# A change to a kernel

A Trainium2 kernel in Tile. Each change is traced through the code before it is run; then its result is given, and at the end why.

## The inputs

From the reference program:

~~~python
kernel_name = 'mk_perceiver_d2_seqx_r4_b8f390'
~~~

The reference program's inputs, by name, type and shape:

~~~text
x: float32 [16, 64, 256]
ctx_1024: float32 [16, 1601, 256]
mask_BxS_ik1: int32 [16, 64]
L0_xattn_Wq: float32 [256, 256]
L0_xattn_bq: float32 [256]
L0_xattn_Wk: float32 [256, 256]
L0_xattn_bk: float32 [256]
L0_xattn_Wv: float32 [256, 256]
L0_xattn_bv: float32 [256]
L0_xattn_Wfc: float32 [256, 256]
L0_xattn_bfc: float32 [256]
L0_attn_W_DQ: float32 [128, 16]
L0_attn_W_UQ: float32 [16, 128]
L0_attn_W_DKV: float32 [256, 16]
L0_attn_W_UKV: float32 [32, 256]
L0_attn_W_QR: float32 [64, 16]
L0_attn_W_KR: float32 [64, 16]
L0_attn_W_O: float32 [16, 16]
L0_attn_q_norm_w: float32 [16]
L0_attn_k_norm_w: float32 [16]
L0_ffn_tile_sigs: float32 [8, 32]
L0_ffn_W: float32 [8, 256, 256]
L0_ffn_b: float32 [8, 256]
L1_xattn_Wq: float32 [256, 256]
L1_xattn_bq: float32 [256]
L1_xattn_Wk: float32 [256, 256]
L1_xattn_bk: float32 [256]
L1_xattn_Wv: float32 [256, 256]
L1_xattn_bv: float32 [256]
L1_attn_W_in: float32 [2056, 256]
L1_attn_conv_w: float32 [512, 1, 4]
L1_attn_conv_b: float32 [512]
L1_attn_A_log: float32 [8, 64]
L1_attn_D: float32 [8]
L1_attn_dt_bias: float32 [8]
L1_attn_W_out: float32 [256, 512]
L1_ffn_gate_w: float32 [64, 256]
L1_ffn_gate_bias: float32 [64]
L1_ffn_We_gate: float32 [64, 256, 128]
L1_ffn_We_up: float32 [64, 256, 128]
L1_ffn_We_down: float32 [64, 128, 256]
L1_ffn_Ws_gate: float32 [256, 128]
L1_ffn_Ws_up: float32 [256, 128]
L1_ffn_Ws_down: float32 [128, 256]
~~~

## The kernel

This version passes the check below. Parts that the changes do not touch are left out, as marked.

~~~python
import math
from contextlib import ExitStack
import numpy as np
import concourse.bass as bass
import concourse.tile as tile
from concourse import mybir
from concourse._compat import with_exitstack
F32 = mybir.dt.float32
I32 = mybir.dt.int32
U32 = mybir.dt.uint32
AF = mybir.ActivationFunctionType
ALU = mybir.AluOpType
AX = mybir.AxisListType
PSUM = bass.MemoryType.PSUM
P = 128
B, S, D = 16, 64, 256
NTOK = B * S
NG = NTOK // P
SK = 1601
KC = 12
KMAIN = KC * P
KREM = SK - KMAIN
H, HD = 16, 16
NT_FFN = 8
# ... lines 25 to 27 left out
E, F, TOPK = 64, 128, 8
# ... lines 29 to 34 left out
_COLS = {}
def _layout(parts):
    at = 0
    for name, width in parts:
        _COLS[name] = (at, width)
        at += width
    return at
NCONST = _layout(
# ... lines 43 to 49 stand in the diff
        ("rev", 8),
        ("pe", 128),
        ("nsel", 2),
        ("kmat", (NL + 1) * 128),
        ("lvl", NL * 64),
        ("before", 128),
        ("ones", 128),
        ("base", 64),
    ]
)
NCONST1 = _COLS["kmat"][0]
def _constants():
    c = np.zeros((P, NCONST), np.float32)
    def put(name, a):
        at, width = _COLS[name]
        c[: a.shape[0], at : at + width] = a.reshape(a.shape[0], width)
# ... lines 66 to 72 stand in the diff
    put("tri", np.broadcast_to((g[None, :] < g[:, None])[None], (P, 8, 8)))
    put("rev", np.broadcast_to((8 - g)[None], (P, 8)))
    pos = np.arange(S, dtype=np.float32)[:, None]
    div = np.exp(np.arange(0, 32, 2, dtype=np.float32) * np.float32(-math.log(10000.0) / 32))
    ang = (pos * div).astype(np.float32)
    pe = np.zeros((S, 32), np.float32)
    pe[:, 0::2] = np.sin(ang)
    pe[:, 1::2] = np.cos(ang)
    put("pe", np.concatenate([pe.T, pe.T], axis=1))
    km = np.zeros((P, NL + 1, P), np.float32)
    lv = np.zeros((P, NL, 64), np.float32)
    for lev in range(NL):
# ... lines 85 to 91 left out
        right = np.array([t for t in range(P) if t % (2 * h) >= h])
        lv[:, lev, :] = (i[:, None] // (2 * h) == right[None, :] // (2 * h)) & (i[:, None] % (2 * h) < h)
    km[:, NL, :] = np.eye(P)
    put("kmat", km)
    put("lvl", lv)
    put("before", (i[:, None] < i[None, :]))
    put("ones", np.ones((P, P)))
    put("base", np.broadcast_to(NOSLOT - CAP * np.arange(E)[None, :], (P, E)))
    put("nsel", (i[:, None] // 64 == np.arange(2)[None, :]))
    return c
def _bc(ap, axis, n):
    v = ap.unsqueeze(axis)
    shape = list(v.shape)
    shape[axis] = n
    return v.to_broadcast(shape)
@with_exitstack
def perceiver_kernel(ctx: ExitStack, tc: tile.TileContext, a: dict, consts: bass.AP, out: bass.AP):
    nc = tc.nc
    V, A, G, T = nc.vector, nc.scalar, nc.gpsimd, nc.tensor
    cst = ctx.enter_context(tc.tile_pool(name="cst", bufs=1))
    small = ctx.enter_context(tc.tile_pool(name="small", bufs=4))
    work = ctx.enter_context(tc.tile_pool(name="work", bufs=2))
    ct = cst.tile([P, NCONST1], F32, name="ct")
    nc.sync.dma_start(out=ct, in_=consts[:, 0:NCONST1])
    def const(name, rows=P):
        at, width = _COLS[name]
        return ct[:rows, at : at + width]
    def const2(name):
        at, width = _COLS[name]
        return ct2[:, at - NCONST1 : at - NCONST1 + width]
    ident = const("ident")
    dram = ctx.enter_context(tc.tile_pool(name="dram", bufs=1, space=bass.MemoryType.DRAM))
    xbuf = dram.tile([NSLOT, D], F32, name="xbuf")
    ybuf = dram.tile([NSLOT, D], F32, name="ybuf")
    x = cst.tile([P, NG, D], F32, name="x")
    nc.scalar.dma_start(out=x, in_=a["x"].rearrange("b s d -> (b s) d").rearrange("(g p) d -> p g d", p=P))
    neghalf = cst.tile([P, 32], F32, name="neghalf")
    G.memset(neghalf, -0.5)
    ones = cst.tile([1, P], F32, name="ones")
    G.memset(ones, 1.0)
    zero = cst.tile([P, P], F32, name="zero")
    G.memset(zero, 0.0)
    xbuf0 = xbuf.rearrange("(p n) (c d) -> p (n c) d", p=P, c=2)
    def clear(lo, hi):
        nc.sync.dma_start(out=xbuf0[:, 2 * lo : 2 * hi, :], in_=_bc(zero, 1, 2 * (hi - lo)))
    flip = [0]
    def evac(dst, src):
        flip[0] ^= 1
        if flip[0]:
            V.tensor_copy(dst, src)
        else:
            A.copy(dst, src)
    def layernorm(src, name, xn=None):
        st = small.tile([P, 6], F32, tag="ln_st", name=f"st_{name}")
        V.bn_stats(st, src)
        mv = small.tile([P, 2], F32, tag="ln_mv", name=f"mv_{name}")
        V.bn_aggr(mv, st)
        ve = small.tile([P, 1], F32, tag="ln_ve", name=f"ve_{name}")
        V.tensor_scalar(ve, mv[:, 1:2], 1e-5, None, ALU.add)
        rs = small.tile([P, 1], F32, tag="ln_rs", name=f"rs_{name}")
        G.tensor_tensor(rs, ve, neghalf[:, 0:1], ALU.pow)
        if xn is None:
            xn = work.tile([P, D], F32, tag="xn", name=f"xn_{name}")
        V.tensor_scalar(xn, src, mv[:, 0:1], rs, ALU.subtract, ALU.mult)
        return xn
    def normed_T(src, name, pool, dst=None):
        xn = layernorm(src, name)
        ps = pool.tile([P, 2, P], F32, tag="t", name=f"psx_{name}")
        for c in range(2):
            T.transpose(ps[:, c, :], xn[:, c * P : (c + 1) * P], ident)
        if dst is None:
# ... lines 163 to 197 stand in the diff
        def add_rows(name, src):
            n = src.shape[0]
            nc.scalar.dma_start(out=rows[at[0] : at[0] + n, :], in_=src)
            where[name] = at[0]
            at[0] += n
        for name in ("L0_xattn_bq", "L0_xattn_bk", "L0_xattn_bv", "L1_xattn_bq", "L1_xattn_bk", "L1_attn_conv_b"):
            add_rows(name, a[name].rearrange("(r p) -> r p", p=P))
        add_rows("L1_attn_A_log", a["L1_attn_A_log"].rearrange("(r n) s -> r (n s)", n=2))
        for name in ("L0_attn_q_norm_w", "L0_attn_k_norm_w"):
            src = a[name]
            nc.scalar.dma_start(
                out=rows[at[0] : at[0] + 1, :].rearrange("r (h d) -> r h d", d=HD),
                in_=_bc(src.unsqueeze(0), 1, 8),
            )
            where[name] = at[0]
            at[0] += 1
        nrow = at[0]
        ps = pst([P, 28], "ps_rows")
        T.transpose(ps[:, 0:nrow], rows[0:nrow, :], ident[0:nrow, 0:nrow])
        cols = cst.tile([P, 28], F32, name="cols")
        V.tensor_copy(cols[:, 0:nrow], ps[:, 0:nrow])
        def col(name, j=0, n=1):
            return cols[:, where[name] + j : where[name] + j + n]
        mi = stg.tile([NG, P], I32, tag="mi", bufs=1, name="mi")
        nc.scalar.dma_start(out=mi, in_=a["mask_BxS_ik1"].rearrange("b s -> (b s)").rearrange("(g p) -> g p", p=P))
        mf = stg.tile([NG, P], F32, tag="mf", bufs=1, name="mf")
        V.tensor_scalar(mf, mi, 0.0, None, ALU.not_equal)
        ps = pst([P, NG], "ps_mask")
        T.transpose(ps, mf, ident[0:NG, 0:NG])
        scl0 = cst.tile([P, NG], F32, name="scl0")
        V.tensor_scalar(scl0, ps, 1.0 / 16.0, None, ALU.mult)
        scl1 = cst.tile([P, NG], F32, name="scl1")
        G.memset(scl1, 1.0 / 16.0)
        def load_w(name, pool=stg, tag="wl"):
            t = pool.tile([P, 2, D], F32, tag=tag, name=f"w_{name}")
# ... lines 233 to 239 stand in the diff
                    T.transpose(pt[:, r, :], w[:, r, c * P : (c + 1) * P], ident)
                evac(o[:, c, :], pt.rearrange("p r k -> p (r k)"))
            return o
        def product(lhs, rhs, name):
            o = w1.tile([P, 2, D], F32, tag=f"pr_{name}", name=f"pr_{name}")
            pm = psm([P, 2, D], f"pspr_{name}")
            for c in range(2):
                for k in range(2):
                    T.matmul(pm[:, c, :], lhsT=lhs[:, k, c * P : (c + 1) * P], rhs=rhs[:, k, :], start=k == 0, stop=k == 1)
            evac(o, pm)
            return o
        def vecs(lhs, rhs_cols, name):
            o = w1.tile([P, 2], F32, tag=f"vc_{name}", name=f"vc_{name}")
            pm = psm([P, 2], f"psvc_{name}")
# ... lines 254 to 257 left out
            return o
        def dot_all(u, v, name):
            o = w1.tile([P, 1], F32, tag=f"dt_{name}", name=f"dt_{name}")
            ub = stg.tile([P, 2, P], F32, tag="ub", bufs=1, name=f"ub_{name}")
            V.tensor_copy(ub, _bc(u, 2, P))
            pm = psm([P, 1], f"psdt_{name}")
            for k in range(2):
# ... lines 265 to 279 stand in the diff
        for k in range(2):
            T.matmul(pm, lhsT=bvb[:, k, :], rhs=wfT[:, k, :], start=k == 0, stop=False)
# ... lines 282 to 374 stand in the diff
            bd = const("bd")
            dq = stg.tile([P, HD], F32, tag="dq", bufs=1, name="dq")
            nc.scalar.dma_start(out=dq, in_=a["L0_attn_W_DQ"])
            uq = stg.tile([HD, P], F32, tag="uq", bufs=1, name="uq")
            nc.scalar.dma_start(out=uq, in_=a["L0_attn_W_UQ"])
            dkv = stg.tile([P, 2, HD], F32, tag="dkv", bufs=1, name="dkv")
            nc.scalar.dma_start(out=dkv, in_=a["L0_attn_W_DKV"].rearrange("(c p) d -> p c d", p=P))
            ukv = stg.tile([2 * HD, 2 * P], F32, tag="ukv", bufs=1, name="ukv")
            nc.scalar.dma_start(out=ukv, in_=a["L0_attn_W_UKV"])
            qr = stg.tile([64, HD], F32, tag="qr", bufs=1, name="qr")
            nc.scalar.dma_start(out=qr, in_=a["L0_attn_W_QR"])
            kr = stg.tile([64, HD], F32, tag="kr", bufs=1, name="kr")
# ... lines 387 to 392 stand in the diff
                T.transpose(pt[:, 16 + 32 * c : 48 + 32 * c], ukv[:, c * P : (c + 1) * P], ident[0:32, 0:32])
            T.transpose(pt[0:HD, 80:96], wo, ident[0:16, 0:16])
            ut = stg.tile([P, 80], F32, tag="ut", bufs=1, name="ut")
            V.tensor_copy(ut, pt[:, 0:80])
# ... lines 397 to 403 stand in the diff
            T.matmul(pm, lhsT=rep(dq, P, HD, "dq"), rhs=rep(ut[:, 0:16], P, HD, "uq"), start=True, stop=True)
            V.tensor_tensor(wqk[:, 0, :], pm, bd, ALU.mult)
            pm = psm([P, P], "ps_bdk")
# ... lines 407 to 522 stand in the diff
            V.scalar_tensor_tensor(sgn, sg, 0.0, pos, ALU.is_lt, ALU.subtract, reverse1=True)
            pt = pst([32, NT_FFN], "ps_sg")
# ... lines 525 to 530 stand in the diff
            V.reduce_max(mx, pm, AX.X)
            key = stg.tile([P, NT_FFN], F32, tag="rkey", bufs=1, name="rkey")
            V.scalar_tensor_tensor(key, pm, mx, const("rev"), ALU.is_ge, ALU.mult)
            km = stg.tile([P, 1], F32, tag="rkm", bufs=1, name="rkm")
# ... lines 535 to 546 stand in the diff
            V.tensor_copy(fb, pm)
            sel = stg.tile([NT_FFN, NT_FFN, P], F32, tag="sel", bufs=1, name="sel")
            V.tensor_copy(sel, _bc(ident[0:NT_FFN, 0:NT_FFN], 2, P))
            ohb = w1.tile([P, NT_FFN, P], F32, name="ohb")
            for half in range(2):
                pm = psm([P, 4, P], f"ps_ohb{half}")
# ... lines 553 to 558 stand in the diff
                nc.sync.dma_start(out=wl, in_=a["L0_ffn_W"][t].rearrange("(c p) d -> p c d", p=P))
                for c in range(2):
                    pt = pst([P, 2, P], f"ps_fw_{t}_{c}")
# ... lines 562 to 578 stand in the diff
                            py,
                            lhsT=xm[:, t, c, :],
                            rhs=fw[:, 2 * h + t, c, :],
# ... lines 582 to 603 stand in the diff
    rt = ctx.enter_context(tc.tile_pool(name="rt", bufs=1))
    rts = ctx.enter_context(tc.tile_pool(name="rts", bufs=2))
    loaded = []
    def load_expert(e):
        wg = ring.tile([P, 2, F], F32, tag="wg", name=f"ewg_{e}")
        wu = ring.tile([P, 2, F], F32, tag="wu", name=f"ewu_{e}")
# ... lines 610 to 614 left out
        loaded.append((e, wg, wu, wd))
    xtok = rt.tile([P, NG, DI], F32, name="xtok")
    xr = xtok[:, :, 0:D]
    xnTm = rt.tile([P, 2, NTOK], F32, name="xnTm")
    wt = rt.tile([P, NG, E], F32, name="wt")
    key = rt.tile([P, NG, E], F32, name="key")
    k8 = rt.tile([P, NG, TOPK], F32, name="k8")
    idx = rt.tile([P, NG, TOPK], I32, name="idx")
    seen = rt.tile([P, E], F32, name="seen")
    most = rt.tile([P, 1], I32, name="most")
# ... lines 625 to 628 left out
    def load_route(psp):
        nc.scalar.dma_start(out=gw, in_=a["L1_ffn_gate_w"])
        nc.scalar.dma_start(out=gb, in_=a["L1_ffn_gate_bias"].partition_broadcast(P))
        pt = psp.tile([P, 2, E], F32, tag="t", name="ps_gw")
        for c in range(2):
            T.transpose(pt[:, c, :], gw[:, c * P : (c + 1) * P], ident[0:E, 0:E])
        V.tensor_copy(gwT, pt)
    def route(g, ps_t, ps_m):
        def tmp(shape, name):
            return rts.tile(shape, F32, tag=name, name=f"{name}_{g}")
        tk = slice(g * P, (g + 1) * P)
        layernorm(x[:, g, :], f"mo{g}", xr[:, g, :])
        pt = ps_t.tile([P, 2, P], F32, tag="t", name=f"psx_mo{g}")
        for c in range(2):
            T.transpose(pt[:, c, :], xr[:, g, c * P : (c + 1) * P], ident)
        evac(xnTm[:, :, tk], pt)
        pl = ps_m.tile([P, E], F32, tag="m", name=f"ps_logit_{g}")
# ... lines 646 to 648 left out
        A.activation(sig, pl, AF.Exp, scale=-1.0)
        V.tensor_scalar(sig, sig, 1.0, None, ALU.add)
        V.reciprocal(sig, sig)
        sc = tmp([P, E], "sc")
        V.tensor_tensor(sc, sig, gb, ALU.add)
        scg = sc.rearrange("p (g k) -> p g k", k=8)
        hi, lo, n = scg, None, 4
        while n:
# ... lines 657 to 659 left out
            if lo is not None:
# ... lines 661 to 665 left out
        more, same = tmp([P, 8, 8], "more"), tmp([P, 8, 8], "same")
# ... lines 667 to 684 left out
        T.matmul(pp, lhsT=const2("before"), rhs=sel, start=True, stop=g == 0)
# ... lines 686 to 721 left out
    with ExitStack() as p2:
        ps_t = p2.enter_context(tc.tile_pool(name="ps_t2", bufs=2, space=PSUM))
        ps_m = p2.enter_context(tc.tile_pool(name="ps_m2", bufs=2, space=PSUM))
        ps_g = p2.enter_context(tc.tile_pool(name="ps_g2", bufs=2, space=PSUM))
        w2 = p2.enter_context(tc.tile_pool(name="w2", bufs=1))
        setup = p2.enter_context(ExitStack())
        wrk = setup.enter_context(tc.tile_pool(name="wrk2", bufs=2))
# ... lines 729 to 756 left out
        xnT = xnTm
# ... lines 758 to 767 left out
        pt = ps_t.tile([P, 2, NH], F32, tag="t", name="ps_wdt")
# ... lines 769 to 790 left out
            xs_ = wrk.tile([P, NTOK], F32, tag="xs", name=f"xs_{j}")
# ... lines 792 to 798 left out
        wrk = p2.enter_context(tc.tile_pool(name="wrk3", bufs=2))
# ... lines 800 to 832 left out
        po = sp("po")
# ... lines 834 to 849 left out
        for g in range(NG):
# ... lines 851 to 875 left out
            cT = wrk.tile([P, 4 * P], F32, tag="cT2", name=f"cT_{g}")
# ... lines 877 to 948 left out
        py = ps_y.tile([P, 2, D], F32, tag="y", name=f"ps_sy_{q}")
# ... lines 950 to 952 left out
    xs = {}
# ... lines 954 to 958 left out
        xs[e] = xg
    xTs, hTs = {}, {}
    def turn(e):
        pt = ps_x.tile([P, 2, CAP], F32, tag="x", name=f"ps_xT_{e}")
        for c in range(2):
            for s in range(NBLK):
                T.transpose(pt[:, c, s * BLK : (s + 1) * BLK], xs[e][:, s, c * P : (c + 1) * P], ident[0:BLK, 0:BLK])
        xT = hid.tile([P, 2, CAP], F32, tag="xT", name=f"xT_{e}")
        V.tensor_copy(xT, pt)
        xTs[e] = xT
    def up(e):
        _, wg, wu, _ = loaded[e + 1]
# ... lines 971 to 981 left out
        py = ps_y.tile([BLK, NBLK, D], F32, tag="y", name=f"ps_ey_{e}")
# ... lines 983 to 1076 left out
~~~

## The check

Each version is built for the chip and then run in the instruction-level simulator with its race detector on. The run must end, and the outputs must be finite and agree with the reference within bounds. A version can fail by a data race, a semaphore race, a deadlock, NaN or inf, wrong values, a read of memory that it has not written, or a refusal by the build. The simulator fills memory that was never written with NaN and refuses most reads of bytes that still belong to an earlier tile. Tile gives a tile its slot at its first write; tiles of one tag take their slots in the order in which the code first writes them, while other ready work may be reordered; a deadlock over slots is found when the kernel is built. The race detector takes semaphore waits and drains, with what follows from them, as order. Queue order serves between TensorE's matmuls and transposes, except in the row-tile case below; on another engine it does not order a compute instruction's write after an earlier compute instruction's read, whatever the distance. It also counts as data races, when nothing orders them, two engines on one PSUM bank and 32-partition quadrant, reads included; two matmuls from different row tiles of one tiling mode into one bank and quadrant; and two Pool instructions in which different Q7 cores both read or both write the same 16 partitions, the cores being counted from each operand's start partition. A wait on an engine's compute instruction covers its earlier compute instructions. Most reads of SBUF or PSUM bytes last written under another tensor's name are refused, padding included.

## Change 1, to the kernel above

~~~diff
--- before.py
+++ after.py
@@ -43,7 +43,7 @@
     [
         ("ident", 128),
         ("bd", 128),
-        ("hmask", 8),
+        ("hmask", 2),
         ("vmask", 128),
         ("causal", 64),
         ("tri", 64),
@@ -66,7 +66,7 @@
     i = np.arange(P)
     put("ident", np.eye(P))
     put("bd", (i[:, None] // HD == i[None, :] // HD))
-    put("hmask", (i[:, None] // HD == np.arange(8)[None, :]))
+    put("hmask", (i[:, None] // HD % 2 == np.arange(2)[None, :]))
     put("vmask", (i[:, None] // 64 == (i[None, :] // HD) % 2))
     put("causal", np.where(np.arange(64)[None, :] <= i[:, None] % 64, 0.0, -1.0e30))
     g = np.arange(8)
@@ -163,35 +163,69 @@
             dst = work.tile([P, 2, P], F32, tag="xnT", name=f"xnT_{name}")
         evac(dst, ps)
         return dst
+    def drive(makers):
+        todo, active, holder, now = list(makers), [], None, 0.0
+        while todo or active:
+            while todo and len(active) < 2:
+                active.append({"gen": todo.pop(0)(), "at": now, "want": False})
+            free = [c for c in active if not c["want"] or holder in (None, id(c))]
+            c = next((c for c in free if c["at"] <= now), None) or min(free, key=lambda c: c["at"])
+            now = max(now, c["at"])
+            if c["want"]:
+                holder, c["want"] = id(c), False
+            got = next(c["gen"], None)
+            if got is None:
+                active.remove(c)
+                continue
+            cost, gap, sign = (*got, "")[0:3]
+            now += cost
+            c["at"] = now + gap
+            if sign == "want":
+                c["want"] = True
+            if sign == "free":
+                holder = None
     with ExitStack() as p1:
-        ps_s = p1.enter_context(tc.tile_pool(name="ps_s", bufs=1, space=PSUM))
-        ps_t = p1.enter_context(tc.tile_pool(name="ps_t", bufs=2, space=PSUM))
-        ps_m = p1.enter_context(tc.tile_pool(name="ps_m", bufs=2, space=PSUM))
+        ps_b = p1.enter_context(tc.tile_pool(name="ps_b", bufs=8, space=PSUM))
         w1 = p1.enter_context(tc.tile_pool(name="w1", bufs=1))
         wrk = p1.enter_context(tc.tile_pool(name="wk", bufs=2))
+        cxa = p1.enter_context(tc.tile_pool(name="cxa", bufs=2))
         setup = p1.enter_context(ExitStack())
         stg = setup.enter_context(tc.tile_pool(name="stg", bufs=4))
-        def psm(shape, name):
-            return ps_m.tile(shape, F32, tag="m", name=name)
-        def pst(shape, name):
-            return ps_t.tile(shape, F32, tag="t", name=name)
-        ctxs = {}
+        cxb = []
+        def psb(shape, name):
+            return ps_b.tile(shape, F32, tag="b", name=name)
+        pst = psm = psb
+        def tile1(shape, name):
+            return wrk.tile(shape, F32, tag="k", bufs=14, name=name)
+        def tile2(shape, name):
+            return wrk.tile(shape, F32, tag="d", bufs=9, name=name)
+        cns, cTs = {}, {}
         def load_ctx(b):
-            cn = cx.tile([P, KC + 1, D], F32, tag="cn", name=f"cn_{b}")
+            if b >= B:
+                return
+            if b % 5 < 2:
+                cn = cxa.tile([P, KC + 1, D], F32, tag="cn", name=f"cn_{b}")
+            else:
+                cn = cxb[0].tile([P, KC + 1, D], F32, tag="cn", bufs=3, name=f"cn_{b}")
             nc.sync.dma_start(out=cn[:, 0:KC, :], in_=a["ctx_1024"][b, 0:KMAIN, :].rearrange("(p c) d -> p c d", c=KC))
             nc.sync.dma_start(out=cn[0:KREM, KC, :], in_=a["ctx_1024"][b, KMAIN:SK, :])
-            cT = cx.tile([P, 2, SK], F32, tag="cT", name=f"cT_{b}")
-            for c in range(2):
-                for q in range(KC // 4):
+            cns[b] = cn
+        def turn_ctx(b):
+            cn = cns[b]
+            cT = (cxb[0] if b // 2 % 2 else cxa).tile([P, 2, SK], F32, tag="cT", bufs=2, name=f"cT_{b}")
+            cTs[b] = cT
+            for q in range(KC // 4):
+                for c in range(2):
                     ps = pst([P, 4, P], f"psc_{b}_{c}_{q}")
                     for j in range(4):
                         T.transpose(ps[:, j, :], cn[:, 4 * q + j, c * P : (c + 1) * P], ident)
                     evac(cT[:, c, q * 512 : (q + 1) * 512], ps.rearrange("p j k -> p (j k)"))
+                    yield 0.55, 0
             ps = pst([P, 2, KREM], f"psr_{b}")
             for c in range(2):
                 T.transpose(ps[:, c, :], cn[0:KREM, KC, c * P : (c + 1) * P], ident[0:KREM, 0:KREM])
             evac(cT[:, :, KMAIN:SK], ps)
-            ctxs[b] = (cn, cT)
+            yield 0.2, 0
         rows = stg.tile([28, P], F32, tag="rows", bufs=1, name="rows")
         at = [0]
         where = {}
@@ -233,7 +267,7 @@
             nc.sync.dma_start(out=t, in_=a[name].rearrange("(c p) d -> p c d", p=P))
             return t
         def transposed(w, name):
-            o = stg.tile([P, 2, D], F32, tag="wT", name=f"wT_{name}")
+            o = stg.tile([P, 2, D], F32, tag="wT", bufs=2, name=f"wT_{name}")
             for c in range(2):
                 pt = pst([P, 2, P], f"pswT_{name}_{c}")
                 for r in range(2):
@@ -265,15 +299,18 @@
                 T.matmul(pm, lhsT=ub[:, k, :], rhs=v[:, k : k + 1], start=k == 0, stop=k == 1)
             V.tensor_copy(o, pm)
             return o
-        wq, wk, wv, wf = (load_w(f"L0_xattn_{n}") for n in ("Wq", "Wk", "Wv", "Wfc"))
+        wq, wk = (load_w(f"L0_xattn_{n}") for n in ("Wq", "Wk"))
+        load_ctx(0)
+        wv, wf = (load_w(f"L0_xattn_{n}") for n in ("Wv", "Wfc"))
+        load_ctx(1)
+        bfc = stg.tile([1, D], F32, tag="brow", bufs=1, name="bfc")
+        nc.scalar.dma_start(out=bfc, in_=a["L0_xattn_bfc"].unsqueeze(0))
         A0 = product(wq, wk, "A0")
         bA0 = vecs(wk, col("L0_xattn_bq", 0, 2), "bA0")
         u0 = vecs(wq, col("L0_xattn_bk", 0, 2), "u0")
         s0 = dot_all(col("L0_xattn_bq", 0, 2), col("L0_xattn_bk", 0, 2), "s0")
         wfT = transposed(wf, "Wfc")
         M0 = product(wv, wfT, "M0")
-        bfc = stg.tile([1, D], F32, tag="brow", bufs=1, name="bfc")
-        nc.scalar.dma_start(out=bfc, in_=a["L0_xattn_bfc"].unsqueeze(0))
         bvb = stg.tile([P, 2, P], F32, tag="ub", bufs=1, name="bvb")
         V.tensor_copy(bvb, _bc(col("L0_xattn_bv", 0, 2), 2, P))
         pm = psm([P, D], "ps_m0")
@@ -282,93 +319,141 @@
         T.matmul(pm, lhsT=ones, rhs=bfc, start=False, stop=True)
         m0 = w1.tile([P, D], F32, name="m0")
         V.tensor_copy(m0, pm)
+        wts = {"a": (A0, bA0, u0, s0, M0, m0)}
         def load_L1():
             wq, wk = (load_w(f"L1_xattn_{n}") for n in ("Wq", "Wk"))
-            wqT, wkT = transposed(wq, "L1q"), transposed(wk, "L1k")
+            M1 = load_w("L1_xattn_Wv", w1, "L1v")
+            m1 = w1.tile([P, D], F32, name="m1")
+            nc.scalar.dma_start(out=m1, in_=a["L1_xattn_bv"].partition_broadcast(P))
+            yield 0, 0
+            wqT = transposed(wq, "L1q")
+            yield 0.6, 0
+            wkT = transposed(wk, "L1k")
+            yield 0.6, 0.5
             A1 = product(wqT, wkT, "A1")
+            yield 0.9, 0
             bA1 = vecs(wkT, col("L1_xattn_bq", 0, 2), "bA1")
             u1 = vecs(wqT, col("L1_xattn_bk", 0, 2), "u1")
             s1 = dot_all(col("L1_xattn_bq", 0, 2), col("L1_xattn_bk", 0, 2), "s1")
-            M1 = load_w("L1_xattn_Wv", w1, "L1v")
-            m1 = w1.tile([P, D], F32, name="m1")
-            nc.scalar.dma_start(out=m1, in_=a["L1_xattn_bv"].partition_broadcast(P))
-            return A1, bA1, u1, s1, M1, m1
-        def cross(g, wts, scl, lay):
-            Aw, bA, u, s, M, m = wts
+            yield 2.0, 0
+            wts["b"] = (A1, bA1, u1, s1, M1, m1)
+        def cross(g, lay):
+            Aw, bA, u, s, M, m = wts[lay]
+            scl = (scl0 if lay == "a" else scl1)[:, g : g + 1]
             nm = f"{lay}_{g}"
             xs = x[:, g, :]
-            xnT = normed_T(xs, f"xa{nm}", ps_t)
-            xb = wrk.tile([P, D], F32, tag="xb", name=f"xb_{nm}")
+            xn = layernorm(xs, f"xa{nm}", tile1([P, D], f"xn_{nm}"))
+            yield 0, 2.7
+            xnT = turned(xn, f"xa{nm}")
+            yield 0.3, 0.5
+            xb = tile1([P, D], f"xb_{nm}")
             G.tensor_tensor(xb, xs, m, ALU.add)
             pq = psm([P, 2, P], f"pq_{nm}")
             for c in range(2):
                 for k in range(2):
                     T.matmul(pq[:, c, :], lhsT=Aw[:, k, c * P : (c + 1) * P], rhs=xnT[:, k, :], start=k == 0, stop=k == 1)
-            qT = wrk.tile([P, 2, P], F32, tag="qT", name=f"qT_{nm}")
-            for c in range(2):
-                V.tensor_scalar(qT[:, c, :], pq[:, c, :], bA[:, c : c + 1], None, ALU.add)
+            qT = tile1([P, 2, P], f"qT_{nm}")
+            V.tensor_scalar(qT[:, 0, :], pq[:, 0, :], bA[:, 0:1], None, ALU.add)
+            A.activation(qT[:, 1, :], pq[:, 1, :], AF.Identity, bias=bA[:, 1:2])
             pc = psm([P, 1], f"pc_{nm}")
             for k in range(2):
                 T.matmul(pc, lhsT=xnT[:, k, :], rhs=u[:, k : k + 1], start=k == 0, stop=k == 1)
             cc = small.tile([P, 1], F32, tag="cc", name=f"cc_{nm}")
             V.tensor_tensor(cc, pc, s, ALU.add)
-            sc = ps_s.tile([P, 4, 512], F32, tag="s", name=f"sc_{nm}")
+            yield 1.3, 0.2, "want"
+            mx4 = small.tile([P, 4], F32, tag="mx4", name=f"mx4_{nm}")
+            scs, pas = [], []
             for j in range(4):
                 n = min(512, SK - 512 * j)
+                sc = psb([P, n], f"sc_{nm}_{j}")
                 for c in range(2):
                     for b in range(2):
                         T.matmul(
-                            sc[b * 64 : (b + 1) * 64, j, 0:n],
+                            sc[b * 64 : (b + 1) * 64, :],
                             lhsT=qT[:, c, b * 64 : (b + 1) * 64],
-                            rhs=ctxs[2 * g + b][1][:, c, 512 * j : 512 * j + n],
+                            rhs=cTs[2 * g + b][:, c, 512 * j : 512 * j + n],
                             start=c == 0,
                             stop=c == 1,
                         )
-            scf = sc.rearrange("p j k -> p (j k)")[:, 0:SK]
+                V.reduce_max(mx4[:, j : j + 1], sc, AX.X)
+                scs.append(sc)
+                if j < 3:
+                    yield 1.75, 0
             mx = small.tile([P, 1], F32, tag="mx", name=f"mx_{nm}")
-            V.reduce_max(mx, scf, AX.X)
+            V.reduce_max(mx, mx4, AX.X)
             tot = small.tile([P, 1], F32, tag="tot", name=f"tot_{nm}")
             V.tensor_tensor(tot, mx, cc, ALU.add)
             off = small.tile([P, 1], F32, tag="off", name=f"off_{nm}")
-            V.tensor_scalar(off, cc, tot, scl[:, g : g + 1], ALU.subtract, ALU.mult)
-            pa = at_p.tile([P, SK], F32, tag="pa", name=f"pa_{nm}")
+            V.tensor_scalar(off, cc, tot, scl, ALU.subtract, ALU.mult)
+            sm4 = small.tile([P, 4], F32, tag="sm4", name=f"sm4_{nm}")
+            for j in range(4):
+                n = min(512, SK - 512 * j)
+                pa = tile2([P, n], f"pa_{nm}_{j}")
+                A.activation(pa, scs[j], AF.Exp, bias=off, scale=scl, accum_out=sm4[:, j : j + 1])
+                pas.append(pa)
+            yield 0.3, 2.0, "free"
             sm = small.tile([P, 1], F32, tag="sm", name=f"sm_{nm}")
-            A.activation(pa, scf, AF.Exp, bias=off, scale=scl[:, g : g + 1], accum_out=sm)
+            V.reduce_sum(sm, sm4, AX.X)
             ri = small.tile([P, 1], F32, tag="ri", name=f"ri_{nm}")
             V.reciprocal(ri, sm)
-            paT = at_p.tile([P, KC + 1, P], F32, tag="paT", bufs=1, name=f"paT_{nm}")
-            for q in range(KC // 4):
-                pt = pst([P, 4, P], f"pspa_{nm}_{q}")
-                for j in range(4):
-                    T.transpose(pt[:, j, :], pa[:, (4 * q + j) * P : (4 * q + j + 1) * P], ident)
-                evac(paT[:, 4 * q : 4 * q + 4, :], pt)
-            pt = pst([KREM, P], f"pspr_{nm}")
-            T.transpose(pt, pa[:, KMAIN:SK], ident)
-            evac(paT[0:KREM, KC, :], pt)
             po = psm([P, D], f"po_{nm}")
-            for k in range(KC + 1):
-                r = P if k < KC else KREM
+            paTs = {}
+            def turn(j):
+                n = min(512, SK - 512 * j)
+                k = (n + P - 1) // P
+                pt = pst([min(n, P), k, P], f"pspa_{nm}_{j}")
+                for i in range(k):
+                    T.transpose(pt[:, i, :], pas[j][:, i * P : min(n, (i + 1) * P)], ident)
+                paT = tile2([min(n, P), k, P], f"paT_{nm}_{j}")
+                evac(paT, pt)
+                paTs[j] = paT
+            def weigh(j, i):
+                k, r = 4 * j + i, P if j < 3 else KREM
                 for b in range(2):
                     T.matmul(
                         po[b * 64 : (b + 1) * 64, :],
-                        lhsT=paT[0:r, k, b * 64 : (b + 1) * 64],
-                        rhs=ctxs[2 * g + b][0][0:r, k, :],
+                        lhsT=paTs[j][:, i, b * 64 : (b + 1) * 64],
+                        rhs=cns[2 * g + b][0:r, k, :],
                         start=k == 0,
                         stop=k == KC,
                     )
-            o = wrk.tile([P, D], F32, tag="ks", bufs=1, name=f"o_{nm}")
+            turn(0)
+            yield 0.55, 0.1
+            turn(1)
+            yield 0.55, 0.1
+            for j in range(3):
+                for i in range(4):
+                    weigh(j, i)
+                    if i == 1:
+                        yield 1.05, 0
+                yield 1.05, 0
+                if j < 2:
+                    turn(j + 2)
+                    yield 0.5, 0
+            weigh(3, 0)
+            yield 0.5, 0.6
+            o = tile1([P, D], f"o_{nm}")
             A.activation(o, po, AF.Copy, scale=ri)
             pt = pst([P, 2, P], f"poT_{nm}")
             for c in range(2):
                 T.transpose(pt[:, c, :], o[:, c * P : (c + 1) * P], ident)
-            oT = wrk.tile([P, 2, P], F32, tag="oT", name=f"oT_{nm}")
+            oT = tile1([P, 2, P], f"oT_{nm}")
             V.tensor_copy(oT, pt)
+            yield 0.3, 0.5
             py = psm([P, D], f"py_{nm}")
             for c in range(2):
                 T.matmul(py, lhsT=oT[:, c, :], rhs=M[:, c, :], start=c == 0, stop=c == 1)
             V.tensor_tensor(xs, py, xb, ALU.add)
+            yield 0.45, 0
+        def turned(xn, name):
+            ps = psb([P, 2, P], f"psx_{name}")
+            for c in range(2):
+                T.transpose(ps[:, c, :], xn[:, c * P : (c + 1) * P], ident)
+            dst = tile1([P, 2, P], f"xnT_{name}")
+            evac(dst, ps)
+            return dst
         def rep(src, k, n, name):
-            o = stg.tile([k, 8, n], F32, tag="rep", bufs=6, name=f"rep_{name}")
+            o = stg.tile([k, 8, n], F32, tag="rep", bufs=4, name=f"rep_{name}")
             V.tensor_copy(o, _bc(src, 1, 8))
             return o.rearrange("k h n -> k (h n)")
         def load_mla():
@@ -387,6 +472,11 @@
             nc.scalar.dma_start(out=kr, in_=a["L0_attn_W_KR"])
             wo = stg.tile([HD, HD], F32, tag="wo", bufs=1, name="wo")
             nc.scalar.dma_start(out=wo, in_=a["L0_attn_W_O"])
+            nw = stg.tile([P, 2, 8, HD], F32, tag="nw", bufs=1, name="nw")
+            for i, n in enumerate("qk"):
+                nc.scalar.dma_start(out=nw[:, i, :, :], in_=_bc(a[f"L0_attn_{n}_norm_w"].partition_broadcast(P), 1, 8))
+            nwf = nw.rearrange("p i h d -> p i (h d)")
+            yield 0, 0
             pt = pst([P, 128], "ps_mla")
             T.transpose(pt[:, 0:16], uq, ident[0:16, 0:16])
             for c in range(2):
@@ -397,7 +487,8 @@
             woT = stg.tile([HD, HD], F32, tag="woT", bufs=1, name="woT")
             V.tensor_copy(woT, pt[0:HD, 80:96])
             ukT = ut[:, 16:80].rearrange("p (c j) -> p c j", c=2)
-            wqk = w1.tile([P, 2, P], F32, name="wqk")
+            yield 0.6, 0.4
+            wqk = w1.tile([P, 3, P], F32, name="wqk")
             wvo = w1.tile([P, P], F32, name="wvo")
             wkr = w1.tile([P, P], F32, name="wkr")
             pm = psm([P, P], "ps_bdq")
@@ -407,116 +498,153 @@
             for c in range(2):
                 T.matmul(pm, lhsT=rep(dkv[:, c, :], P, HD, f"dk{c}"), rhs=rep(ukT[:, c, 0:HD], P, HD, f"uk{c}"), start=c == 0, stop=c == 1)
             V.tensor_tensor(wqk[:, 1, :], pm, bd, ALU.mult)
+            V.tensor_tensor(wqk[:, 2, :], wqk[:, 1, :], nwf[:, 0, :], ALU.mult)
+            V.tensor_tensor(wqk[:, 2, :], wqk[:, 2, :], nwf[:, 1, :], ALU.mult)
+            yield 0.8, 0
             pm = psm([P, P], "ps_bdr")
             T.matmul(pm, lhsT=rep(kr, 64, HD, "kr"), rhs=rep(qr, 64, HD, "qr"), start=True, stop=True)
             V.tensor_tensor(wkr, pm, bd, ALU.mult)
+            V.tensor_tensor(wkr, wkr, nwf[:, 0, :], ALU.mult)
             pm = psm([HD, HD], "ps_avT")
             for c in range(2):
                 T.matmul(pm, lhsT=ukT[:, c, HD : 2 * HD], rhs=dkv[:, c, :], start=c == 0, stop=c == 1)
             avT = stg.tile([HD, HD], F32, tag="avT", bufs=1, name="avT")
             V.tensor_copy(avT, pm)
+            yield 0.5, 0.4
             pm = psm([P, P], "ps_bdv")
             T.matmul(pm, lhsT=rep(avT, HD, HD, "av"), rhs=rep(woT, HD, HD, "wo"), start=True, stop=True)
             V.tensor_tensor(wvo, pm, bd, ALU.mult)
-            wn = w1.tile([P, 1], F32, name="wn")
-            V.tensor_tensor(wn, col("L0_attn_q_norm_w"), col("L0_attn_k_norm_w"), ALU.mult)
-            return wqk, wvo, wkr, wn
-        def mla(g, wts):
-            wqk, wvo, wkr, wn = wts
+            vbs = [w1.tile([P, 2, 4, 34], F32, name=f"vb{i}") for i in range(4)]
+            for vb in vbs:
+                V.tensor_copy(vb[:, :, :, 32:34], _bc(_bc(const("nsel"), 1, 4), 1, 2))
+            wts["m"] = (wqk, wvo, wkr, vbs)
+            yield 0.3, 0
+        def mla(g):
+            wqk, wvo, wkr, vbs = wts["m"]
             xs = x[:, g, :]
-            xnT = normed_T(xs, f"ml{g}", ps_t)
-            pq = psm([P, 2, 2 * P], f"mq_{g}")
-            for c in range(2):
-                T.matmul(pq[:, c, :], lhsT=xnT[:, c, :], rhs=wqk.rearrange("p j k -> p (j k)"), start=True, stop=True)
-            pqf = pq.rearrange("p c k -> p (c k)")
-            sq = wrk.tile([P, 512], F32, tag="s1", name=f"msq_{g}")
-            A.activation(sq, pqf, AF.Square)
+            xn = layernorm(xs, f"ml{g}", tile1([P, D], f"xn_ml{g}"))
+            yield 0, 2.7
+            xnT = turned(xn, f"ml{g}")
+            yield 0.3, 0.5
+            pqs = []
+            sq = tile2([P, 2, 2 * P], f"msq_{g}")
+            for c in range(2):
+                pq = psm([P, 3 * P], f"mq_{g}_{c}")
+                T.matmul(pq, lhsT=xnT[:, c, :], rhs=wqk.rearrange("p j k -> p (j k)"), start=True, stop=True)
+                A.activation(sq[:, c, :], pq[:, 0 : 2 * P], AF.Square)
+                pqs.append(pq)
             ms = small.tile([P, 32], F32, tag="mms", name=f"mms_{g}")
-            V.reduce_sum(ms, sq.rearrange("p (n d) -> p n d", d=HD), AX.X)
+            V.reduce_sum(ms, sq.rearrange("p c (n d) -> p (c n) d", d=HD), AX.X)
             me = small.tile([P, 32], F32, tag="mme", name=f"mme_{g}")
             V.tensor_scalar(me, ms, 1.0 / HD, EPS_RMS, ALU.mult, ALU.add)
             rr = small.tile([P, 32], F32, tag="mrr", name=f"mrr_{g}")
-            G.tensor_tensor(rr, me, neghalf, ALU.pow)
-            qk = wrk.tile([P, 512], F32, tag="qk", bufs=1, name=f"mqk_{g}")
-            V.tensor_tensor(
-                qk.rearrange("p (n d) -> p n d", d=HD),
-                pqf.rearrange("p (n d) -> p n d", d=HD),
-                _bc(rr, 2, HD),
-                ALU.mult,
-            )
-            pt = pst([P, 4, P], f"mt_{g}")
-            for j in range(4):
-                T.transpose(pt[:, j, :], qk[:, j * P : (j + 1) * P], ident)
-            ptv = pt.rearrange("p (c j) k -> p c j k", c=2)
-            qT = wrk.tile([P, 2, P], F32, tag="qT", name=f"mqT_{g}")
-            V.tensor_copy(qT, ptv[:, :, 0, :])
-            ks = wrk.tile([P, 2, P], F32, tag="ks", bufs=1, name=f"mks_{g}")
-            V.tensor_scalar(ks, ptv[:, :, 1, :], wn, None, ALU.mult)
-            pk = psm([P, 2, P], f"mk_{g}")
-            for c in range(2):
-                T.matmul(pk[:, c, :], lhsT=wkr, rhs=xnT[:, c, :], start=True, stop=True)
-            kT = wrk.tile([P, 2, P], F32, tag="kT", name=f"mkT_{g}")
-            V.scalar_tensor_tensor(kT, pk, col("L0_attn_q_norm_w"), ks, ALU.mult, ALU.add)
-            sm = small.tile([P, H], F32, tag="msm", name=f"msm_{g}")
-            po = ps_t.tile([P, D], F32, tag="t", name=f"mo_{g}")
-            eTs, vbs = [], []
-            for c in range(2):
-                kb = wrk.tile([P, 2, 8, 64], F32, tag="kb", bufs=1, name=f"mkb_{g}_{c}")
-                G.tensor_tensor(
+            V.tensor_scalar(rr.bitcast(I32), me.bitcast(I32), -0.5, 1597463007.0, ALU.mult, ALU.add)
+            for i in range(4):
+                t = small.tile([P, 32], F32, tag="mt", name=f"mt_{g}_{i}")
+                V.tensor_tensor(t, rr, rr, ALU.mult)
+                V.scalar_tensor_tensor(t, t, -0.5, me, ALU.mult, ALU.mult)
+                V.scalar_tensor_tensor(rr, t, 1.5, rr, ALU.add, ALU.mult)
+            qk = tile2([P, 2, 2, P], f"mqk_{g}")
+            for c in range(2):
+                pv = pqs[c].rearrange("p (j n d) -> p j n d", j=3, d=HD)
+                rv = rr.rearrange("p (c j n) -> p c j n", c=2, j=2)
+                for j in range(2):
+                    V.tensor_tensor(
+                        qk[:, c, j, :].rearrange("p (n d) -> p n d", d=HD), pv[:, 2 * j, :, :], _bc(rv[:, c, j, :], 2, HD), ALU.mult
+                    )
+            yield 0.7, 0.1
+            vs = []
+            for c in range(2):
+                xd = tile1([P, 2, 2, 64], f"mxd_{g}_{c}")
+                G.tensor_copy(xd, _bc(xnT[:, c, :].rearrange("p (b k) -> p b k", b=2), 2, 2))
+                pv = psm([P, 2, P], f"mv_{g}_{c}")
+                for b in range(2):
+                    T.matmul(pv[:, b, :], lhsT=xd[:, b, :, :].rearrange("p j k -> p (j k)"), rhs=wvo, start=True, stop=True)
+                vb = vbs[2 * (g % 2) + c]
+                V.tensor_tensor(
+                    vb[:, :, :, 0:32],
+                    pv.rearrange("p b (j k) -> p b j k", k=32),
+                    _bc(const("vmask").rearrange("p (j k) -> p j k", k=32), 1, 2),
+                    ALU.mult,
+                )
+                vs.append(vb)
+            yield 0.9, 3.5
+            ptq = pst([P, 2, P], f"mtq_{g}")
+            ptk = pst([P, 2, P], f"mtk_{g}")
+            for c in range(2):
+                T.transpose(ptq[:, c, :], qk[:, c, 0, :], ident)
+            qT = tile1([P, 2, P], f"mqT_{g}")
+            A.copy(qT, ptq)
+            for c in range(2):
+                T.matmul(ptk[:, c, :], lhsT=wkr, rhs=xnT[:, c, :], start=True, stop=False)
+                T.matmul(ptk[:, c, :], lhsT=qk[:, c, 1, :], rhs=ident, start=False, stop=True)
+            kbs = []
+            for c in range(2):
+                kb = tile1([P, 2, 2, 64], f"mkb_{g}_{c}")
+                V.tensor_tensor(
                     kb,
-                    _bc(kT[:, c, :].rearrange("p (b k) -> p b k", b=2), 2, 8),
+                    _bc(ptk[:, c, :].rearrange("p (b k) -> p b k", b=2), 2, 2),
                     _bc(_bc(const("hmask"), 1, 2), 3, 64),
                     ALU.mult,
                 )
+                kbs.append(kb)
+            yield 1.2, 1.0
+            ees, eTs = [], []
+            for c in range(2):
                 pss = psm([P, 512], f"ms_{g}_{c}")
-                for b in range(2):
-                    T.matmul(
-                        pss[b * 64 : (b + 1) * 64, :],
-                        lhsT=qT[:, c, b * 64 : (b + 1) * 64],
-                        rhs=kb[:, b, :, :].rearrange("p h k -> p (h k)"),
-                        start=True,
-                        stop=True,
-                    )
-                s1 = wrk.tile([P, 8, 64], F32, tag="s1", name=f"ms1_{g}_{c}")
+                for r in range(4):
+                    for b in range(2):
+                        T.matmul(
+                            pss[b * 64 : (b + 1) * 64, r * P : (r + 1) * P],
+                            lhsT=qT[r * 32 : (r + 1) * 32, c, b * 64 : (b + 1) * 64],
+                            rhs=kbs[c][r * 32 : (r + 1) * 32, b, :, :].rearrange("p h k -> p (h k)"),
+                            start=True,
+                            stop=True,
+                        )
+                s1 = tile2([P, 8, 64], f"ms1_{g}_{c}")
                 V.tensor_tensor(s1, pss.rearrange("p (h k) -> p h k", h=8), _bc(const("causal"), 1, 8), ALU.add)
                 mx = small.tile([P, 8], F32, tag="mmx", name=f"mmx_{g}_{c}")
                 V.reduce_max(mx, s1, AX.X)
                 V.tensor_tensor(s1, s1, _bc(mx, 2, 64), ALU.subtract)
-                ee = wrk.tile([P, 8, 64], F32, tag="ee", name=f"mee_{g}_{c}")
+                ee = tile2([P, 8, 64], f"mee_{g}_{c}")
                 A.activation(ee, s1, AF.Exp, scale=1.0 / math.sqrt(HD))
-                V.reduce_sum(sm[:, c * 8 : (c + 1) * 8], ee, AX.X)
+                ees.append(ee)
+                yield 1.0, 2.0 * c
+            for c in range(2):
                 pe = pst([P, 4, P], f"mpe_{g}_{c}")
                 for j in range(4):
-                    T.transpose(pe[:, j, :], ee[:, 2 * j : 2 * j + 2, :].rearrange("p h k -> p (h k)"), ident)
-                eT = wrk.tile([P, 4, P], F32, tag="eT", name=f"meT_{g}_{c}")
-                evac(eT, pe)
-                xd = wrk.tile([P, 2, 2, 64], F32, tag="xd", bufs=1, name=f"mxd_{g}_{c}")
-                V.tensor_copy(xd, _bc(xnT[:, c, :].rearrange("p (b k) -> p b k", b=2), 2, 2))
-                pv = psm([P, 2, P], f"mv_{g}_{c}")
-                for b in range(2):
-                    T.matmul(pv[:, b, :], lhsT=xd[:, b, :, :].rearrange("p j k -> p (j k)"), rhs=wvo, start=True, stop=True)
-                vb = wrk.tile([P, 2, P], F32, tag="vb", name=f"mvb_{g}_{c}")
-                V.tensor_tensor(vb, pv, _bc(const("vmask"), 1, 2), ALU.mult)
+                    T.transpose(pe[:, j, :], ees[c][:, 2 * j : 2 * j + 2, :].rearrange("p h k -> p (h k)"), ident)
+                eT = tile2([P, 4, P], f"meT_{g}_{c}")
+                A.copy(eT, pe)
                 eTs.append(eT)
-                vbs.append(vb)
+                yield 0.55, 1.0
+            po = psm([P, 8, 34], f"mo_{g}")
             for c in range(2):
                 for j in range(4):
                     for b in range(2):
                         T.matmul(
-                            po[b * 64 : (b + 1) * 64, c * P + j * 32 : c * P + (j + 1) * 32],
+                            po[b * 64 : (b + 1) * 64, 4 * c + j, :],
                             lhsT=eTs[c][:, j, b * 64 : (b + 1) * 64],
-                            rhs=vbs[c][:, b, j * 32 : (j + 1) * 32],
+                            rhs=vs[c][:, b, j, :],
                             start=True,
                             stop=True,
                         )
-            ri = small.tile([P, H], F32, tag="mri", name=f"mri_{g}")
-            V.reciprocal(ri, sm)
-            y = wrk.tile([P, D], F32, tag="xb", name=f"my_{g}")
-            V.tensor_tensor(y.rearrange("p (h d) -> p h d", d=HD), po.rearrange("p (h d) -> p h d", d=HD), _bc(ri, 2, HD), ALU.mult)
+            ri = small.tile([P, 8, 2], F32, tag="mri", name=f"mri_{g}")
+            V.reciprocal(ri, po[:, :, 32:34])
+            y = tile1([P, D], f"my_{g}")
+            V.tensor_tensor(
+                y.rearrange("p (j h d) -> p j h d", h=2, d=HD),
+                po[:, :, 0:32].rearrange("p j (h d) -> p j h d", d=HD),
+                _bc(ri, 3, HD),
+                ALU.mult,
+            )
             V.tensor_tensor(xs, xs, y, ALU.add)
+            yield 2.0, 0.8
         def load_ffn():
             sg = stg.tile([NT_FFN, 32], F32, tag="sg", bufs=1, name="sg")
             nc.scalar.dma_start(out=sg, in_=a["L0_ffn_tile_sigs"])
+            bs = stg.tile([NT_FFN, D], F32, tag="bs", bufs=1, name="bs")
+            nc.scalar.dma_start(out=bs, in_=a["L0_ffn_b"])
             pos = stg.tile([NT_FFN, 32], F32, tag="sgp", bufs=1, name="sgp")
             V.tensor_scalar(pos, sg, 0.0, None, ALU.is_gt)
             sgn = stg.tile([NT_FFN, 32], F32, tag="sgn", bufs=1, name="sgn")
@@ -525,6 +653,7 @@
             T.transpose(pt, sgn, ident[0:NT_FFN, 0:NT_FFN])
             sgT = stg.tile([32, NT_FFN], F32, tag="sgT", bufs=1, name="sgT")
             V.tensor_copy(sgT, pt)
+            yield 0.1, 0.5
             pm = psm([P, NT_FFN], "ps_route")
             T.matmul(pm, lhsT=const("pe", 32), rhs=sgT, start=True, stop=True)
             mx = stg.tile([P, 1], F32, tag="rmx", bufs=1, name="rmx")
@@ -535,12 +664,12 @@
             V.reduce_max(km, key, AX.X)
             oh = stg.tile([P, NT_FFN], F32, tag="roh", bufs=1, name="roh")
             V.tensor_scalar(oh, key, km, None, ALU.is_equal)
+            yield 0.2, 1.2
             pt = pst([NT_FFN, P], "ps_oh")
             T.transpose(pt, oh, ident)
             ohT = stg.tile([NT_FFN, P], F32, tag="ohT", bufs=1, name="ohT")
             V.tensor_copy(ohT, pt)
-            bs = stg.tile([NT_FFN, D], F32, tag="bs", bufs=1, name="bs")
-            nc.scalar.dma_start(out=bs, in_=a["L0_ffn_b"])
+            yield 0.2, 0.5
             pm = psm([P, D], "ps_fb")
             T.matmul(pm, lhsT=ohT, rhs=bs, start=True, stop=True)
             fb = w1.tile([P, D], F32, name="fb")
@@ -553,6 +682,7 @@
                 for j in range(4):
                     T.matmul(pm[:, j, :], lhsT=sel[:, half * 4 + j, :], rhs=ohT, start=True, stop=True)
                 evac(ohb[:, half * 4 : half * 4 + 4, :], pm)
+            yield 1.5, 0
             fw = w1.tile([P, NT_FFN, 2, D], F32, name="fw")
             for t in range(NT_FFN):
                 wl = stg.tile([P, 2, D], F32, tag="wl", name=f"fwl_{t}")
@@ -562,17 +692,21 @@
                     for r in range(2):
                         T.transpose(pt[:, r, :], wl[:, r, c * P : (c + 1) * P], ident)
                     evac(fw[:, t, c, :], pt.rearrange("p r k -> p (r k)"))
-            return fw, ohb, fb
-        def ffn(g, wts):
-            fw, ohb, fb = wts
+                yield 0.6, 0.3
+            wts["f"] = (fw, ohb, fb)
+        def ffn(g):
+            fw, ohb, fb = wts["f"]
             xs = x[:, g, :]
-            xnT = normed_T(xs, f"ff{g}", ps_t)
-            xb = wrk.tile([P, D], F32, tag="xb", name=f"fxb_{g}")
+            xn = layernorm(xs, f"ff{g}", tile1([P, D], f"xn_ff{g}"))
+            yield 0, 2.7
+            xnT = turned(xn, f"ff{g}")
+            xb = tile1([P, D], f"fxb_{g}")
             G.tensor_tensor(xb, xs, fb, ALU.add)
+            yield 0.3, 1.2
             py = psm([P, D], f"fpy_{g}")
             for h in range(4):
-                xm = wrk.tile([P, 2, 2, P], F32, tag="xm", name=f"fxm_{g}_{h}")
-                (V, G)[h % 2].tensor_tensor(xm, _bc(xnT, 1, 2), _bc(ohb[:, 2 * h : 2 * h + 2, :], 2, 2), ALU.mult)
+                xm = tile2([P, 2, 2, P], f"fxm_{g}_{h}")
+                V.tensor_tensor(xm, _bc(xnT, 1, 2), _bc(ohb[:, 2 * h : 2 * h + 2, :], 2, 2), ALU.mult)
                 for t in range(2):
                     for c in range(2):
                         T.matmul(
@@ -582,22 +716,35 @@
                             start=h + t + c == 0,
                             stop=h == 3 and t == 1 and c == 1,
                         )
+                yield 1.0 if h else 1.0, 0
             V.tensor_tensor(xs, py, xb, ALU.add)
-        wts0 = (A0, bA0, u0, s0, M0, m0)
-        wts_mla, wts_ffn, wts1 = load_mla(), load_ffn(), load_L1()
-        setup.close()
-        cx = p1.enter_context(tc.tile_pool(name="cx", bufs=4))
-        at_p = p1.enter_context(tc.tile_pool(name="at_p", bufs=2))
-        for g in range(NG + 1):
-            if g < NG:
-                load_ctx(2 * g)
-                load_ctx(2 * g + 1)
+            yield 0, 0.4
+        def chain(g):
+            yield from turn_ctx(2 * g)
+            yield from turn_ctx(2 * g + 1)
+            if g:
+                load_ctx(2 * g + 2)
+                load_ctx(2 * g + 3)
                 clear(12 * g, 12 * g + 12)
-                cross(g, wts0, scl0, "a")
-            if g > 0:
-                mla(g - 1, wts_mla)
-                ffn(g - 1, wts_ffn)
-                cross(g - 1, wts1, scl1, "b")
+            yield from cross(g, "a")
+            while "ready" not in wts:
+                yield 0, 0.5
+            yield from mla(g)
+            yield from ffn(g)
+            yield from cross(g, "b")
+        def prepare():
+            yield from load_L1()
+            yield from load_mla()
+            yield from load_ffn()
+            setup.close()
+            cxb.append(p1.enter_context(tc.tile_pool(name="cxb", bufs=2)))
+            load_ctx(2)
+            load_ctx(3)
+            clear(0, 12)
+            wts["ready"] = True
+        def maker(g):
+            return lambda: chain(g)
+        drive([maker(0), prepare] + [maker(g) for g in range(1, NG)])
     cst2 = ctx.enter_context(tc.tile_pool(name="cst2", bufs=1))
     ct2 = cst2.tile([P, NCONST - NCONST1], F32, name="ct2")
     ring = ctx.enter_context(tc.tile_pool(name="ring", bufs=4))
~~~

### Trace

1. Hunks in order.
- `hmask` narrows to 2 columns (head parity).
- `drive` interleaves two generators, with a want/free lock.
- Three PSUM pools become `ps_b`: tag "b", 8 one-bank slots. New SBUF tags "k" (14) and "d" (9); pools `cxa`, `cxb`.
- `load_ctx` and `turn_ctx` are split; `wT` gets 2 slots, `rep` 4; loads move earlier.
- `cross`: four score banks, per-chunk max, Exp and sum; `qT` is evacuated by V and A.
- `load_mla`: `nw`, a third `wqk` block, four `vbs`.
- `mla`: Newton rsqrt, accumulation in `ptk`, K=32 score matmuls, sums through `nsel`.
- `load_ffn` and `ffn`: yields and tags. `chain` and `prepare` replace the loop.

2. Does the trace reach a name before it exists? Chain 0 needs `cns[0]` and `cns[1]`, loaded in the setup lines. Chain 1 is created only when `prepare` ends, after `cxb.append`, `load_ctx(2)` and `load_ctx(3)`. Chain g reads `cns[2g]`, which chain g-1 loads right after its two `turn_ctx`, long before chain g-2 finishes. Chain 7 asks for 16 and 17, and `if b >= B: return` covers them. Every yield is a tuple, so `got is None` marks only the end of a generator.

3. Can the context slots deadlock? `cn` in `cxa` (2 slots): b = 0, 1, 5, 6, 10, 11, 15. In `cxb` (3 slots): 2, 3, 4, 7, 8, 9, 12, 13, 14.
- Chain 1 loads 4 into the free third slot; 5 needs the release of `cn_0` or `cn_1`, which comes after `cross(0, "b")`.
- Chain 2 loads 6 (the other slot of chain 0) and 7 (after chain 1 ends).
- Chain 4 loads 10 (slot of 5 or 6) and 11 (after chain 3 ends).
- Chain 6 loads 14 and 15 on the same pattern.
Each load waits only for an older chain, whose inputs were loaded earlier. `cT` alternates by `b // 2 % 2` with two slots per pool, one pair per live chain. No cycle forms.

4. PSUM slots. Across a yield `cross` holds at most 3 `sc` banks; the fourth is made in the same step as the four Exp calls that free them all. The lock keeps the other chain out of this section. That chain holds `po` or `py` (one bank) across yields, and two more at most inside a step (`pqs`, or `ptq` with `ptk`). The peak is under 8. Each tile fits a bank: `pq` 384, `po` 8×34 = 272, `pss` 512 fp32.

5. Tag "d". `cross` holds 4 tiles at a yield (`pa` 0 to 3; later `pa` 2, 3 with `paT` 0, 1) and 5 inside `turn`. `mla` holds at most 3. The worst pair is 4 + 5 = 9, equal to `bufs=9`. Tag "k" needs at most 8 tiles in `mla` and 6 in `cross`, 14 even with no release. `wT`: `wfT` is released by `ps_m0`, then `wqT` and `wkT` take the two slots.

6. SBUF bytes per partition once `cxb` opens, with padding to 32 B.
- `cst`: 2624 + 8192 + 128 + 512 + 512 + 128 + 64 = 12160.
- `w1`: 8192 + 2048 + 16384 + 4096 + 1024 + 1536 + 1024 + 4352 + 192 = 38848.
- `wk`: 14336 + 18432 = 32768.
- `cxa`: 2×13312 + 2×12832 = 52288. `cxb`: 3×13312 + 2×12832 = 65600.
- `small`, printed tags: 992×4 = 3968. `work`: up to 4096.
The sum is 209728 against about 212992 (208 KiB). Any tags of `small` in lines left out are not counted; the printed part leaves about 3,100 B.

7. Two engines on one bank: `V.tensor_scalar(qT[:, 0, :], pq[:, 0, :], …)` beside `A.activation(qT[:, 1, :], pq[:, 1, :], …)`; V's max and A's Exp on `sc`; A's Square and V's multiply on `pqs`. Tile serializes two engines on one bank within a tensor, so each pair gets a wait.

8. First writes. `vb[:, :, :, 32:34]` is written in `load_mla` and `vb[:, :, :, 0:32]` in `mla`, both before the `po` matmul. `mx4` and `sm4` get all four columns. For j = 3: n = 1601 − 1536 = 65, k = 1, `pt` is [65, 1, 128], and `weigh(3, 0)` has k = 12 = KC with r = KREM, giving `stop`. `kb` reads one PSUM input, `ptk`. `G.tensor_copy(xd, …)` stays in SBUF with both operands from partition 0.

9. Values in `mla`. `sq` covers blocks 0 and 1 (plain q, k); `qk[:, c, 1]` takes block 2 times the k factor, which equals the old `wn` scaling, since the columns of `wqk` are the head dimensions. `wkr` scaled on its columns matches the old per-partition q-norm scalar. In `ptk`, c = 0 starts and finishes before `start=True` of c = 1 clears the bits, so no open group is broken. The integer seed is formed in fp32 with relative error near 2^-24, and four Newton steps follow. Rows 32r to 32r+31 hold heads 2r and 2r+1, `hmask` separates them, and column r·128 + h·64 is head 2r+h, matching the `(h k)` view. `nsel` sums partitions 0-63 and 64-127, one head each. The arithmetic agrees with the old version.

10. The score matmuls. `lhsT=qT[r * 32 : (r + 1) * 32, c, b * 64 : (b + 1) * 64]` has K = 32, M = 64, and the output is `pss[b * 64 : (b + 1) * 64, r * P : (r + 1) * P]`. The Trainium skill, "TensorE: Matmul & The Clock Gate", states that the row tile follows the operands' start partition, one of 0, 32, 64, 96, so these starts are legal and distinct. For g = 0, c = 0:
- r = 0, b = 0: row tile 0, partitions 0-63, columns 0-127.
- r = 0, b = 1: row tile 0, partitions 64-127.
- r = 1, b = 0: row tile 32, partitions 0-63, columns 128-255.
- r = 3, b = 1: row tile 96, partitions 64-127, columns 384-511.
`pss` is one [128, 512] fp32 tile, one bank. Does anything separate r = 0 from r = 1 on quadrants 0 and 1? Both are TensorE writes to disjoint columns, and Tile gives two TensorE instructions queue order only. Their inputs `qT` and `kbs[0]` are each written whole by one instruction, so the waits fall before r = 0 and none lies between the eight matmuls. The Trainium skill, "PSUM — Partial Sum Buffer", states that different row tiles may not access one bank at the same time, that software must synchronize them, and that disjoint columns still collide. All eight share the 32×64 tiling mode. This is the pattern the detector counts.

11. Other matmuls: `sc`, both `po` and `pv` use K = 128 from partition 0; `weigh(3, 0)` uses 65 rows from partition 0. No row tiles differ there; in all but `pv` the column tiles do, on different quadrants.

12. Weighing. The slot counts close and the printed space fits with about 3 KiB left, so a refusal by the build is possible but not shown. The row-tile conflict in `pss` holds on every schedule and is met in `mla(0)`, c = 0, at the r = 1 matmul. The work before it shows no fault. The forecast is a data race of the PSUM bank kind.

Verdict before the run: it fails with a data race (chance of passing: 7 in 100).

### Result

The version failed with a data race.

~~~text
PsumBankConflict: PSUM bank conflict (core 0): PE WRITE(ms_0_0_852) and the earlier PE WRITE(ms_0_0_852) both use PSUM bank 6, partitions 0-31, and nothing orders them: the earlier instruction is PE instruction #292 and engine PE is only synchronized with PE instructions through #289. PSUM collision: two Tensor Engine matmuls from different row tiles (stationary operands at SBUF partitions 0 and 32, tiling mode 32x64) write the same PSUM bank quadrant (partitions 0-63 and 0-63) without ordering. The PE array runs different row tiles of one tiling mode concurrently; on trn2 this is NRT error 1004 (PSUM_COLLISION) at 4 or more fp32 columns per matmul and silently wrong sums at 1-2 columns.
Prior Instruction I-853 :  PE Matmult wait:S[Activation_49]>=39 out=[dt.float32@ms_0_0_852_set:[[512, 64], [1, 128]]] in=[dt.float32@mkb_0_0_843_set:[[256, 32], [1, 128]], dt.float32@mqT_0_837_set:[[256, 32], [1, 64]]] start_tensor_calc=True stop_tensor_calc=True tile_size=(32, 64) tile_position=(0, 0) 
Current Instruction I-855 :  PE Matmult out=[dt.float32@ms_0_0_852_set+128:[[512, 64], [1, 128]]] in=[dt.float32@mkb_0_0_843_set+8192:[[256, 32], [1, 128]], dt.float32@mqT_0_837_set+8192:[[256, 32], [1, 64]]] start_tensor_calc=True stop_tensor_calc=True tile_size=(32, 64) tile_position=(32, 0) 
~~~

## Trying a fix

Step 10 of the trace found this fault: `ms_0_0_852` is `pss` for g = 0, c = 0. I-853 is r = 0, b = 0 at row tile 0; I-855 is r = 1, b = 0 at row tile 32, column 128 of the same bank. Each row tile needs its own PSUM tile.

~~~diff
--- before.py
+++ after.py
@@ -592,9 +592,10 @@
             ees, eTs = [], []
             for c in range(2):
-                pss = psm([P, 512], f"ms_{g}_{c}")
+                s1 = tile2([P, 8, 64], f"ms1_{g}_{c}")
                 for r in range(4):
+                    pss = psm([P, P], f"ms_{g}_{c}_{r}")
                     for b in range(2):
                         T.matmul(
-                            pss[b * 64 : (b + 1) * 64, r * P : (r + 1) * P],
+                            pss[b * 64 : (b + 1) * 64, :],
                             lhsT=qT[r * 32 : (r + 1) * 32, c, b * 64 : (b + 1) * 64],
                             rhs=kbs[c][r * 32 : (r + 1) * 32, b, :, :].rearrange("p h k -> p (h k)"),
@@ -602,6 +603,10 @@
                             stop=True,
                         )
-                s1 = tile2([P, 8, 64], f"ms1_{g}_{c}")
-                V.tensor_tensor(s1, pss.rearrange("p (h k) -> p h k", h=8), _bc(const("causal"), 1, 8), ALU.add)
+                    V.tensor_tensor(
+                        s1[:, 2 * r : 2 * r + 2, :],
+                        pss.rearrange("p (h k) -> p h k", h=2),
+                        _bc(const("causal"), 1, 2),
+                        ALU.add,
+                    )
                 mx = small.tile([P, 8], F32, tag="mmx", name=f"mmx_{g}_{c}")
                 V.reduce_max(mx, s1, AX.X)
~~~

Each `pss` now takes its own bank and holds one row tile; its two matmuls differ only in column tile and quadrant. Slot reuse waits for the V add. Four such banks beside three held `sc` banks make 7 of 8, so no slot deadlock is expected. `s1` keeps its head order and tag count. The failed run had been built, so SBUF space fits; a later fault that the stop at `mla(0)` hid remains the main risk. Chance of passing: 85 in 100.

The patched version passed the check.

The pass confirms the cause and the patch cures the fault: row tiles now write different banks, with no wait added between them, though it was not run on a chip. The price is eight narrower V adds per `mla` call instead of two, and four PSUM slots per `c` instead of one. An eight-column `hmask` with K = 128 matmuls would also mend it, but takes back part of the change.

## Why change 1 failed

The deciding rule is in the Trainium skill, "PSUM — Partial Sum Buffer": different row tiles may not use one bank at once, and software must order them. Before the change, each score matmul took all 128 rows of `qT[:, c, b * 64 : (b + 1) * 64]`, so there was a single row tile, where queue order serves.

A chip would be harmed by the failing version: at 128 fp32 columns per matmul, above the threshold of 4, that skill page reports error 1004 (not run on a chip).

The trace in hindsight. The forecast was right. Step 10 decided it, naming the pair of matmuls that the message reports.

The first run reached the simulator, so the build had accepted the space of step 6 and found no slot deadlock in steps 3 to 5. Step 6 had used an approximate limit of 208 KiB; step 2's "long before chain g-2 finishes" was an estimate. That run stopped before outputs were compared. The patched version keeps the head order of step 9 in `s1` and passed, so in the simulator its values agree with the reference within bounds.

To carry over. When a change cuts a matmul's contraction into slices that start at partitions 0, 32, 64 or 96, list the PSUM tile and quadrants that each slice writes. Two row tiles of one tiling mode in one bank and quadrant collide even on disjoint columns, unless a wait or a drain orders them.
